# A change to a kernel

A Trainium2 kernel in raw Bass for eight cores. Each change is traced through the code before it is run; then its result is given, and at the end why.

## The inputs

From the reference program:

~~~python
kernel_name = 'mk_seq_postln_d1_jaxref_2048_ff2b0a'
def setup_inputs(seed: int = 0):
    np.random.seed(seed)
    _w = jnp.asarray
    def _L0_attn_setup():
        import jax, jax.numpy as jnp
        import numpy as np
        H = 16
        KVH = 4
        D = 128
        HID = 2048
        EPS = 1e-06
        GROUPS = H // KVH
        def elu_plus_one(x):
            return jax.nn.elu(x) + 1.0
        def _repeat_kv(x, b, s):
            x = x.reshape(b, s, KVH, 1, D)
            x = jnp.broadcast_to(x, (b, s, KVH, GROUPS, D))
            return x.reshape(b, s, H * D)
        def _split_heads(x, b, s, nh):
            return x.reshape(b, s, nh, D).transpose(0, 2, 1, 3)
        key = jax.random.key(seed)
        ks = jax.random.split(key, 8)
        s = 0.02
        return {'hidden_states': jax.random.normal(ks[0], (2, 4096, HID), jnp.float32), 'Wq': jax.random.normal(ks[1], (H * D, HID), jnp.float32) * s, 'bq': jnp.zeros((H * D,), jnp.float32), 'Wk': jax.random.normal(ks[2], (KVH * D, HID), jnp.float32) * s, 'bk': jnp.zeros((KVH * D,), jnp.float32), 'Wv': jax.random.normal(ks[3], (KVH * D, HID), jnp.float32) * s, 'bv': jnp.zeros((KVH * D,), jnp.float32), 'Wo': jax.random.normal(ks[4], (HID, H * D), jnp.float32) * s}
    _L0_attn_in = _L0_attn_setup()
    def _L0_ffn_setup():
        import jax, jax.numpy as jnp
        import numpy as np
        D_MODEL = 2048
        D_FF = 8192
        def absmean_quant(w):
            scale = jnp.mean(jnp.abs(w))
            mask = (jnp.abs(w) >= scale * 0.7).astype(w.dtype)
            return jnp.sign(w) * mask
        key = jax.random.key(seed)
        k_x, k_w1, k_w2 = jax.random.split(key, 3)
        x = jax.random.normal(k_x, (4, 4096, D_MODEL), dtype=jnp.float32)
        w1 = jax.random.normal(k_w1, (D_FF, D_MODEL), dtype=jnp.float32)
        b1 = jnp.zeros((D_FF,), dtype=jnp.float32)
        w2 = jax.random.normal(k_w2, (D_MODEL, D_FF), dtype=jnp.float32)
        b2 = jnp.zeros((D_MODEL,), dtype=jnp.float32)
        return {'x': x, 'w1': w1, 'b1': b1, 'w2': w2, 'b2': b2}
    _L0_ffn_in = _L0_ffn_setup()
    _d = {
        "L0_attn_hidden_states": _L0_attn_in["hidden_states"],
        "L0_attn_Wq": _L0_attn_in["Wq"],
        "L0_attn_bq": _L0_attn_in["bq"],
        "L0_attn_Wk": _L0_attn_in["Wk"],
        "L0_attn_bk": _L0_attn_in["bk"],
        "L0_attn_Wv": _L0_attn_in["Wv"],
        "L0_attn_bv": _L0_attn_in["bv"],
        "L0_attn_Wo": _L0_attn_in["Wo"],
        "L0_ffn_w1": _L0_ffn_in["w1"],
        "L0_ffn_b1": _L0_ffn_in["b1"],
        "L0_ffn_w2": _L0_ffn_in["w2"],
        "L0_ffn_b2": _L0_ffn_in["b2"],
    }
    _x0 = _d["L0_attn_hidden_states"]
    _d["L0_attn_hidden_states"] = jax.random.normal(jax.random.fold_in(jax.random.key(seed), 1), (4, 4096, 2048), dtype=_x0.dtype)
    del _x0
    return _d
~~~

## The kernel

This version passes the check below. Parts that the changes do not touch are left out, as marked.

~~~python
import contextlib
import numpy as np
import concourse.bass as bass
import concourse.mybir as mybir
from concourse.bass_utils import run_bass_kernel_spmd
F32 = mybir.dt.float32
BF16 = mybir.dt.bfloat16
FP8 = mybir.dt.float8e4
AF = mybir.ActivationFunctionType
ALU = mybir.AluOpType
EPS_ATTN = 1e-6
EPS_LN = 1e-5
CBAR = float(np.float32(0.7978845608))
K2048 = CBAR * 2048.0
C24 = float(2.0 ** -24)
C07 = float(np.float32(0.7))
KB = 1024
NSC = 32
NCH = 16
NFC = 64
W_KV0 = 6
NW_KV = 22
NW_Q = 32
NW_WO = 14
NW_ATT = NW_KV + NW_Q
NW_FULL = NW_ATT + NW_WO
NW_HALF = 2 * (128 - NW_FULL)
NW_ALL = NW_FULL + NW_HALF
NW_COL2 = NW_ALL - 64
NU = 64
NU_CL = 4
THR2_QUAD = 58
def w_behind_kv(sc):
    a = sc - W_KV0
    return range(a, a + 1) if 0 <= a < NW_KV else range(0)
def w_behind_q(n):
    return range(NW_KV + n // 2, NW_KV + (n + 1) // 2)
def w_behind_wo(i):
    a = NW_ATT + i // 3
    return range(a, a + 1) if i % 3 == 0 and i < 3 * NW_WO else range(0)
def w_behind_u(u):
    n = THR2_QUAD - 2
    return range(NW_HALF * min(u, n) // n, NW_HALF * min(u + 1, n) // n)
def w_slot(i):
    return i % 2 if i < NW_ATT else (i - NW_ATT) % 3
QORD = [(ic, t) for ic in range(13) for t in range(4)]
QORD += [(ic, t) for t in range(4) for ic in range(13, 16)]
ITEMS = [(0, 0), (0, 1), (1, 0), (1, 1), (0, 2), (0, 3), (1, 2), (1, 3)]
ITEMS += [(c, g) for c in range(2, NCH) for g in range(4)]
LAST = {c: ITEMS.index((c, 3)) for c in range(NCH)}
ENDS = {i: c for c, i in LAST.items()}
WO_BANK = [7, 1, 2, 0]
CL_BANK = [[3, 1, 2, 0], [4, 7, 5, 6], [0, 1, 2, 3], [4, 5, 6, 7]]
F2_BANK = [[4, 5, 6, 7], [0, 1, 2, 3]]
THR1_ITEM = 34
W1_PRE = 4
PRE_ITEM = [48, 52, 56, 60]
W2_PRE = 3
def build_nc():
    nc = bass.Bass("TRN2", target_bir_lowering=False)
    es = contextlib.ExitStack()
    def din(name, shape):
        return nc.dram_tensor(name, shape, F32, kind="ExternalInput").ap()
# ... lines 64 to 70 left out
    w2h = din("w2h", [4, 16, 128, 2048])
# ... lines 72 to 76 left out
    out = nc.dram_tensor("out", [2048, 2048], F32, kind="ExternalOutput").ap()
    x1s = nc.dram_tensor("x1s", [16, 128, 2048], F32, kind="Internal").ap()
    hd = nc.dram_tensor("hd", [2, 2, 128, 64 * 512], BF16, kind="Internal").ap()
    zs = nc.dram_tensor("zs", [16, 128, 2048], F32, kind="Internal").ap()
    w2qd = nc.dram_tensor("w2qd", [4, 128, 64 * 512], FP8, kind="Internal").ap()
    R1 = nc.alloc_sbuf_tensor("R1", [128, 32768], BF16)
    R3 = nc.alloc_sbuf_tensor("R3", [128, 32768], BF16)
    RW = nc.alloc_sbuf_tensor("RW", [128, 16384], BF16)
    MA = nc.alloc_sbuf_tensor("MA", [128, 4096], F32)
    MB = nc.alloc_sbuf_tensor("MB", [128, 4096], F32)
    MC = nc.alloc_sbuf_tensor("MC", [128, 3072], F32)
    r1, r1f = R1.ap(), R1.bitcast(F32).ap()
    r3, r3f, r38 = R3.ap(), R3.bitcast(F32).ap(), R3.bitcast(FP8).ap()
    rw, rwf, rw8 = RW.ap(), RW.bitcast(F32).ap(), RW.bitcast(FP8).ap()
    maf, mab = MA.ap(), MA.bitcast(BF16).ap()
    mbf, mbb, mb8 = MB.ap(), MB.bitcast(BF16).ap(), MB.bitcast(FP8).ap()
    mcf, mcb, mc8 = MC.ap(), MC.bitcast(BF16).ap(), MC.bitcast(FP8).ap()
    ident = nc.alloc_sbuf_tensor("ident", [128, 128], BF16).ap()
    kvsb = nc.alloc_sbuf_tensor("kvsb", [128, 512], BF16).ap()
    ksrep = nc.alloc_sbuf_tensor("ksrep", [128, 512], BF16).ap()
    bq_sb = nc.alloc_sbuf_tensor("bq_sb", [128, 16], F32).ap()
    bq1_sb = nc.alloc_sbuf_tensor("bq1_sb", [128, 16], F32).ap()
    b1_sb = nc.alloc_sbuf_tensor("b1_sb", [128, 64], F32).ap()
    stats = nc.alloc_sbuf_tensor("stats", [128, 8 * 24], F32).ap()
    mv = nc.alloc_sbuf_tensor("mv", [128, 16], F32).ap()
    lnv = nc.alloc_sbuf_tensor("lnv", [128, 8], F32).ap()
    rstd = nc.alloc_sbuf_tensor("rstd", [128, 8], F32).ap()
    thr = nc.alloc_sbuf_tensor("thr", [128, 8], F32).ap()
    c_none = nc.alloc_sbuf_tensor("c_none", [128, 1], F32).ap()
    c_eps_at = nc.alloc_sbuf_tensor("c_eps_at", [128, 1], F32).ap()
    c_eps_ln = nc.alloc_sbuf_tensor("c_eps_ln", [128, 1], F32).ap()
    PBt = [nc.alloc_psum_tensor(f"PB{i}", [128, 512], F32) for i in range(8)]
    PB = [t.ap() for t in PBt]
    PBb = [t.bitcast(BF16).ap() for t in PBt]
    def x_oth(blk, dc):
        return r3[:, blk * 8192 + dc * 512: blk * 8192 + (dc + 1) * 512]
    def x_own(t, dc):
        return r1[:, t * 8192 + dc * 512: t * 8192 + (dc + 1) * 512]
    def x_quarter(blk, q):
        base = r3 if blk < 4 else r1
        o = (blk % 4) * 8192 + q * 2048
        return base[:, o:o + 2048]
    def wk_sb(dc):
        return rw[:, dc * 512:(dc + 1) * 512]
    def wv_sb(dc):
        return rw[:, 8192 + dc * 512: 8192 + (dc + 1) * 512]
    def stage(j):
        return maf[:, j * 2048:(j + 1) * 2048] if j < 2 else mbf[:, 0:2048]
    def wq_sb(ic):
        o = (ic % 3) * 2048
        return mbb[:, o:o + 2048]
    bk1bc, bvbc = mbf[:, 2048:2560], mbf[:, 2560:3072]
    b8t = mb8[:, 8 * KB:10 * KB]
    def kb1(sc):
        return mbf[:, 3072 + (sc % 2) * 512: 3072 + (sc % 2 + 1) * 512]
    def ek(sc):
        return mcf[:, (sc % 2) * 512:(sc % 2 + 1) * 512]
    def sk_sb(sc):
        return mcb[:, 2048 + (sc % 2) * 512: 2048 + (sc % 2 + 1) * 512]
    def sv_sb(sc):
        o = 4096 + (sc % 2) * 516
        return mcb[:, o:o + 516]
    def stage_half(u):
        o = (0, 1024, 3072)[u % 3]
        return mbf[:, o:o + 1024]
# ... lines 142 to 144 left out
    def eq(n):
        return kb1(n)
    def rn(m):
        return ek(m)
    def sq_sb(n):
        return mcb[:, 2048 + (n % 4) * 512: 2048 + (n % 4 + 1) * 512]
    def attn(t, ic):
        return r3[:, t * 8192 + ic * 512: t * 8192 + (ic + 1) * 512]
    def attn_chunk(c, ic):
        o = (c // 4) * 8192 + ic * 512 + (c % 4) * 128
        return r3[:, o:o + 128]
    def x1T_chunk(c, half):
        v = r3.rearrange("p (t dc s) -> p t dc s", t=4, dc=16)
        return v[:, c // 4, half * 8:(half + 1) * 8, (c % 4) * 128:(c % 4 + 1) * 128]
    def wo_sb(ic, g):
        base, o = (rw, 0) if g < 2 else (r1, 0)
        o += ic * 1024 + (g % 2) * 512
        return base[:, o:o + 512]
    def wo_pair(half, pr):
        base, o = (rw, 0) if half == 0 else (r1, 0)
        return base[:, o + pr * 2048: o + (pr + 1) * 2048]
    def yslot(c):
        o = 8192 + (c % 3) * 2048
        return r1f[:, o:o + 2048]
    b2bc = r1f[:, 14336:16384]
    x1bf = mbb[:, 6144:8192]
    def w1q_sb(k):
        return mc8[:, (k % 4) * 2048:(k % 4 + 1) * 2048]
    def zt(i):
        return mcf[:, 2048 + (i % 2) * 512: 2048 + (i % 2 + 1) * 512]
    def w2q_sb(s, g, q):
        if s == 0 and g == 0 and q < W2_PRE:
            return mb8[:, (10 + 2 * q) * KB:(12 + 2 * q) * KB]
        return r38[:, q * 2048:(q + 1) * 2048]
    def w_half_block(fc, hf):
        return w1q_sb(fc)[:, hf * 1024:(hf + 1) * 1024]
    def w_sum(j, i):
        o = (j % 2) * 5120 + i * 1024
        return rw8[:, o:o + 1024]
    def xblk(P, hf, th):
        o = (2 * P + th) * 8192 + hf * 4096
        return r3[:, o:o + 4096]
    def xsum(P, i):
        o = (P * 3 + i) * 4096
        return r1[:, o:o + 4096]
    def tq(u, i):
        o = 2560 + ((u % 2) * 4 + i) * 512
        return rwf[:, o:o + 512]
    def hb(P, half, par):
        base, o = (rw, 13312) if P == 0 else (r1, 30720)
        o += half * 1024 + par * 512
        return base[:, o:o + 512]
    def hb_half(P, half):
        base, o = (rw, 13312) if P == 0 else (r1, 30720)
        return base[:, o + half * 1024: o + (half + 1) * 1024]
    def hid(fc, half):
        if half == 0:
            o = (24576 + fc * 512) if fc < 12 else (fc - 12) * 512 if fc < 60 else 30720 + (fc - 60) * 512
            return r1[:, o:o + 512]
        if fc < 32:
            return rw[:, fc * 512:(fc + 1) * 512]
        return r3[:, 16384 + (fc - 32) * 512: 16384 + (fc - 31) * 512]
    def hid_rows(a, b, half):
        base, o = (r1, (24576 + a * 512) if a < 12 else (a - 12) * 512 if a < 60 else 30720) if half == 0 else (
            (rw, a * 512) if a < 32 else (r3, 16384 + (a - 32) * 512))
        return base[:, o:o + (b - a) * 512]
    def zre(c):
        return stage(c % 3)
    zbuf = stage
    def st(c, g):
        return stats[:, (c % 8) * 24 + g * 6:(c % 8) * 24 + (g + 1) * 6]
    def st_all(c):
        return stats[:, (c % 8) * 24:(c % 8 + 1) * 24]
    def sem(name):
        return es.enter_context(nc.semaphore(name))
    def sems(name, n):
        return [sem(f"{name}{i}") for i in range(n)]
    d_bq, d_b1, d_bk, d_bv, d_b2 = [sem(n) for n in ("d_bq", "d_b1", "d_bk", "d_bv", "d_b2")]
    d_wk, d_wv, d_x0 = sems("d_wk", 4), sems("d_wv", 4), sems("d_x0_", 4)
    d_x = sems("d_x", 8)
    d_st = sems("d_st", 3)
    d_h = sems("d_h", 3)
    d_wq = sems("d_wq", 3)
    d_wo = sems("d_wo", 2)
    d_yi, d_y, d_x1 = sems("d_yi", 3), sems("d_y", 3), sems("d_x1_", 3)
    d_w2s = sems("d_w2s", 2)
    d_hs = sems("d_hs", 4)
    d_ha, d_hb = sems("d_ha", 4), sems("d_hb", 4)
# ... lines 233 to 235 left out
    t_k, t_v, t_kv, t_q, t_n, t_qk, t_wo, t_tr, t_thr, t_cl, t_m, t_w2, t_z = [
        sem(n) for n in ("t_k", "t_v", "t_kv", "t_q", "t_n", "t_qk", "t_wo", "t_tr", "t_thr",
                         "t_cl", "t_m", "t_w2", "t_z")]
    (v_init, v_kb, v_sk, v_sv, v_kvev, v_m, v_sq, v_at, v_y, v_bn, v_ag, v_x1, v_xb, v_thr,
     v_b, v_w1, v_w2, v_z, v_bz, v_ln, v_lt, v_bs, v_q) = [
        sem(n) for n in ("v_init", "v_kb", "v_sk", "v_sv", "v_kvev", "v_m", "v_sq", "v_at", "v_y",
                         "v_bn", "v_ag", "v_x1", "v_xb", "v_thr", "v_b", "v_w1", "v_w2", "v_z",
                         "v_bz", "v_ln", "v_lt", "v_bs", "v_q")]
    a_e, a_abs, a_eq, a_l, a_r, a_x1T, a_ls, a_rs, a_h, a_c, a_ls2, a_rs2 = [
        sem(n) for n in ("a_e", "a_abs", "a_eq", "a_l", "a_r", "a_x1T", "a_ls", "a_rs", "a_h",
                         "a_c", "a_ls2", "a_rs2")]
    p_id, p_b2, p_bs, p_q, p_c = [sem(n) for n in ("p_id", "p_b2", "p_bs", "p_q", "p_c")]
    M1, M4, M5, M6, M7, M2, M3 = range(1, 8)
    def n_m(u, i):
        return 7 * (u - NU_CL) + i
    C1, C4, C5 = 1, 2, 3
    def n_c(u, i):
        return 3 * (u - NU_CL) + i
    VD, VG, VH, VF, VC21, VC12 = range(1, 7)
    def n_q(u, i):
        return 6 * (u - NU_CL) + i
    HF, H21, H12, H22 = range(1, 5)
    def n_h(u, i):
        return 4 * u + i
    def n_hs(j):
        return 16 * (j + 1)
    Q5, Q1, Q6, Q7, Q2 = range(1, 6)
    def n_qs(j, i):
        return 5 * (j - NU_CL // 2) + i
    def n_pc(u):
        return 2 * (u - NU_CL) + 2
    def m_bank(u, i):
        return (n_m(u, i) - 1) % 8
    THR2_BANK = m_bank(THR2_QUAD, M7)
    N_THR = [0, 5, 11]
    N_W = [16 * (1 + sum(w_slot(b) == w_slot(i) for b in range(i))) for i in range(NW_FULL)]
    W_PREV = [max([b for b in range(i) if w_slot(b) == w_slot(i)], default=-1) for i in range(NW_FULL)]
    N_ST = [sum(w_slot(b) == j for b in range(NW_FULL)) for j in range(3)]
    def w_tile(i):
        return w1h[i] if i < 64 else w2h[(i - 64) // 16, (i - 64) % 16]
    def w_half(u):
        return w_tile(NW_FULL + u // 2)[:, (u % 2) * 1024:(u % 2 + 1) * 1024]
    def w1_load_no(k):
        return 16 * (N_ST[k % 2] + k // 2 + 1)
    def w2_load_no(r):
        return 16 * (N_ST[r % 3] + (32 if r % 3 < 2 else 0) + r // 3 + 1)
    def n_zst(i):
        return 16 * (i // 2 + 1)
    def sync_program(e):
# ... lines 285 to 289 left out
        def load_hid(P, half, a, b, signal):
            e.wait_ge(d_hs[2 * P + half], n_hs((b - 1) // 2))
            e.dma_start(out=hid_rows(a, b, half),
                        in_=hd[P, half, :, a * 512:b * 512]).then_inc(signal, 16)
        def load_w(i):
            if W_PREV[i] >= 0:
                e.wait_ge(a_abs, W_PREV[i] + 1)
            e.dma_start(out=stage(w_slot(i)), in_=w_tile(i)).then_inc(d_st[w_slot(i)], 16)
# ... lines 298 to 309 left out
        def load_w1(k):
            if k >= 2:
                e.wait_ge(v_w1, k - 1)
            else:
                e.wait_ge(a_abs, NW_FULL - 1 + k)
            e.dma_start(out=stage(k % 2), in_=w1h[k]).then_inc(d_st[k % 2], 16)
        def load_half(u):
            if u < 2:
                e.wait_ge(a_abs, NW_FULL)
            elif u == 2:
                e.wait_ge(t_tr, 2 * NCH)
            else:
                e.wait_ge(a_abs, NW_FULL + u - 2)
            e.dma_start(out=stage_half(u), in_=w_half(u)).then_inc(d_h[u % 3], 16)
        for k in range(5):
            load_w1(k)
        for h in range(3):
            load_half(h)
        for u in range(NU):
            if 5 + u < NFC and u >= 1:
                load_w1(4 + u)
            for h in w_behind_u(u - 1) if u >= 1 else ():
                if h + 3 < NW_HALF:
                    load_half(h + 3)
            if u == 32:
                load_hid(0, 0, 0, 12, d_ha[0])
        load_w1(NFC - 1)
        def load_w2(r):
            if r < 2:
                e.wait_ge(v_w1, 63 + r)
            elif r == 2:
                e.wait_ge(a_abs, NW_ALL)
            else:
                e.wait_ge(v_w2, r - 2)
            e.dma_start(out=stage(r % 3), in_=w2h[r // 16, r % 16]).then_inc(d_st[r % 3], 16)
        for r in range(3):
            load_w2(r)
        e.wait_ge(t_m, n_m(62, M3))
        load_hid(0, 0, 12, 36, d_ha[1])
        load_w2(3)
        e.wait_ge(t_m, n_m(63, M3))
        load_hid(0, 0, 36, 60, d_ha[2])
        load_w2(4)
        e.wait_ge(d_hs[2], n_hs(31))
        e.wait_ge(d_hs[3], n_hs(31))
        load_hid(0, 0, 60, 64, d_ha[3])
        e.wait_ge(v_q, n_q(63, VC12))
        e.wait_ge(p_c, n_pc(63))
        e.wait_ge(a_h, n_h(63, H22))
        e.wait_ge(d_hs[1], n_hs(31))
        for i in range(4):
            load_w2(5 + i)
            load_hid(0, 1, 16 * i, 16 * i + 16, d_hb[i])
        for r in range(9, 64):
            load_w2(r)
        e.wait_ge(t_z, 28)
        load_hid(1, 0, 0, 12, d_ha[0])
# ... lines 367 to 369 left out
        def reload_w2(g, qt):
            if qt < 3:
                e.wait_ge(t_w2, 15 * (3 + g) + 4 * (qt + 1))
            else:
                e.wait_ge(t_z, 8 * (4 + g))
            e.dma_start(out=r38[:, qt * 8192:(qt + 1) * 8192],
                        in_=w2qd[g, :, qt * 8192:(qt + 1) * 8192]).then_inc(d_w2l[qt], 16)
# ... lines 377 to 387 left out
    def gpsimd_program(e):
# ... lines 389 to 431 left out
        def sum_block(j, i):
            a11, a12 = w_half_block(2 * j, 0), w_half_block(2 * j, 1)
            a21, a22 = w_half_block(2 * j + 1, 0), w_half_block(2 * j + 1, 1)
            if i == Q5:
                e.wait_ge(v_w1, 2 * j + 1)
                if j >= 4:
                    e.wait_ge(t_m, n_m(2 * (j - 2) + 1, M3))
                e.tensor_tensor(w_sum(j, 0), a11, a12, ALU.add, saturate=False).then_inc(p_q)
            else:
                if i == Q1:
                    e.wait_ge(v_w1, 2 * j + 2)
                x, y, op, k = {Q1: (a11, a22, ALU.add, 1), Q6: (a21, a11, ALU.subtract, 2),
                               Q7: (a12, a22, ALU.subtract, 3), Q2: (a21, a22, ALU.add, 4)}[i]
                e.tensor_tensor(w_sum(j, k), x, y, op, saturate=False).then_inc(p_q)
        def last_sums(u):
            e.wait_ge(v_q, n_q(u, VC12))
            e.tensor_tensor(tq(u, 3), tq(u, 3), tq(u, 2), ALU.add).then_inc(p_c)
            e.wait_ge(p_c, n_pc(u) - 1)
            e.tensor_tensor(tq(u, 3), tq(u, 3), tq(u, 1), ALU.subtract).then_inc(p_c)
        for i in (Q5, Q1, Q6, Q7, Q2):
            sum_block(2, i)
        for u in range(NU_CL, NU):
            j, P = u // 2, u % 2
            if u > NU_CL:
                last_sums(u - 1)
            if j + 1 < 32:
                for i in (Q5,) if P == 0 else (Q1, Q6, Q7, Q2):
                    sum_block(j + 1, i)
        last_sums(NU - 1)
        def store_w2(g, q):
            e.wait_ge(v_w2, g * 16 + q + 1)
            e.dma_start(out=w2qd[g, :, q * 2048:(q + 1) * 2048],
                        in_=w2q_sb(0, g, q)).then_inc(d_w2s[g % 2], 16)
        def store_z(s, g, c):
            i = s * 32 + g * 8 + c
            e.wait_ge(v_z, i + 1)
            e.dma_start(out=zs[s * 8 + c, :, g * 512:(g + 1) * 512], in_=zt(i)).then_inc(d_zs[i % 2], 16)
# ... lines 469 to 503 left out
    def tensor_program(e):
        def kv_products(sc):
            e.wait_ge(v_sk, sc + 1)
            e.wait_ge(v_sv, sc + 1)
            for h in range(4):
                ins = e.matmul(PB[4 + h][:, 0:129], sk_sb(sc)[:, h * 128:(h + 1) * 128],
                               sv_sb(sc)[:, h * 129:(h + 1) * 129],
                               start=(sc == 0), stop=(sc == NSC - 1))
            ins.then_inc(t_kv)
# ... lines 513 to 575 left out
        def threshold(no, bank):
            e.wait_ge(v_thr, N_THR[no] + no + 2)
            e.matmul(PB[bank][:, 0:1], ones, thr[:, 6:7], start=True, stop=True).then_inc(t_thr)
# ... lines 579 to 622 left out
        def product(u, i, w, x):
            for dc in range(8):
                ins = e.matmul(PB[m_bank(u, i)], w[:, dc * 128:(dc + 1) * 128], x[:, dc * 512:(dc + 1) * 512],
                               start=(dc == 0), stop=(dc == 7))
            ins.then_inc(t_m)
        for u in range(NU_CL, NU):
            j, P = u // 2, u % 2
            first = u == NU_CL
            if u == THR2_QUAD:
                e.wait_ge(v_q, n_q(u - 1, VH))
                threshold(1, THR2_BANK)
            if P == 0:
                e.wait_ge(p_q, n_qs(j, Q1))
            if u < NU_CL + 2:
                e.wait_ge(v_bs, 2 * P + 2)
            if first:
                e.wait_ge(a_h, 12)
            elif u >= NU_CL + 2:
                e.wait_ge(v_q, n_q(u - 2, VC12))
            product(u, M1, w_sum(j, 1), xsum(P, 0))
            if u < NU_CL + 2:
                e.wait_ge(v_bs, 4 + 2 * P + 2)
            if not first:
                e.wait_ge(a_c, n_c(u - 1, C1))
            product(u, M4, w_half_block(2 * j + 1, 1), xblk(P, 1, 0))
            if not first:
                e.wait_ge(a_c, n_c(u - 1, C4))
            product(u, M5, w_sum(j, 0), xblk(P, 1, 1))
            if P == 0:
                e.wait_ge(p_q, n_qs(j, Q6))
            if u < NU_CL + 2:
                e.wait_ge(p_bs, P + 1)
            if not first:
                e.wait_ge(a_c, n_c(u - 1, C5))
            product(u, M6, w_sum(j, 2), xsum(P, 1))
            if P == 0:
                e.wait_ge(p_q, n_qs(j, Q7))
            if u == THR2_QUAD:
                e.wait_ge(v_thr, N_THR[2])
            if first:
                e.wait_ge(a_h, 16)
            else:
                e.wait_ge(v_q, n_q(u - 1, VH))
            product(u, M7, w_sum(j, 3), xsum(P, 2))
            if P == 0:
                e.wait_ge(p_q, n_qs(j, Q2))
            if not first:
                e.wait_ge(v_q, n_q(u - 1, VF))
            product(u, M2, w_sum(j, 4), xblk(P, 0, 0))
            if not first:
                e.wait_ge(v_q, n_q(u - 1, VC21))
            product(u, M3, w_half_block(2 * j, 0), xblk(P, 0, 1))
        for s in range(2):
            for g in range(4 if s == 0 else 3):
                for P in range(2):
                    p = s * 8 + 2 * g + P
                    for q in range(16):
# ... lines 680 to 688 left out
                        for j in range(4):
                            fc = 4 * q + j
                            for cc in range(4):
                                if fc == 0:
                                    if p >= 2:
                                        e.wait_ge(v_z, 4 * (p - 2) + cc + 1)
                                    elif p == 0:
                                        e.wait_ge(v_q, n_q(62, VC12))
                                        e.wait_ge(a_c, n_c(63, C5))
                                    elif cc == 0:
                                        e.wait_ge(v_q, n_q(63, VC12))
                                ins = e.matmul(PB[F2_BANK[P][cc]], hid(fc, P)[:, cc * 128:(cc + 1) * 128],
                                               w2q_sb(s, g, q)[:, j * 512:(j + 1) * 512],
                                               start=(fc == 0), stop=(fc == 63))
# ... lines 703 to 718 left out
    def vector_program(e):
# ... lines 720 to 750 left out
        def normalise(m):
            e.wait_ge(t_qk, m + 1)
            e.wait_ge(a_r, m + 1)
            e.tensor_tensor(attn(QORD[m][1], QORD[m][0]), PB[3 + m % 2], rn(m), ALU.mult).then_inc(v_at)
        e.wait_ge(v_sv, NSC)
        for n, (ic, t) in enumerate(QORD):
# ... lines 757 to 761 left out
            e.scalar_tensor_tensor(sq_sb(n), PB[n % 3], bq1_sb[:, ic:ic + 1], eq(n),
                                   ALU.add, ALU.max).then_inc(v_sq)
            if n >= 3:
                normalise(n - 3)
        normalise(61)
        def make_threshold(no):
            b = N_THR[no] + no
            if no == 0:
                e.wait_ge(a_abs, 64)
                res = wres[:, 0:64]
                e.tensor_scalar(res, wsum[:, 0:64], -K2048, None, ALU.add).then_inc(v_thr)
            else:
                nf = NW_FULL - 64
                res = wres
                e.wait_ge(a_abs, NW_ALL)
                e.tensor_scalar(res[:, 0:nf], wsum[:, 64:NW_FULL], -K2048, None, ALU.add).then_inc(v_thr)
                e.tensor_scalar(res[:, nf:], wsum[:, NW_FULL:], -K2048 / 2, None, ALU.add).then_inc(v_thr)
            e.wait_ge(v_thr, b + 1)
            e.reduce_sum(thr[:, 6:7], res, mybir.AxisListType.X).then_inc(v_thr)
            e.wait_ge(t_thr, no + 1)
            bank = 4 if no == 0 else THR2_BANK
            e.tensor_scalar(thr[:, 4:5], PB[bank][:, 0:1], C24, CBAR, ALU.mult, ALU.add).then_inc(v_thr)
            e.wait_ge(v_thr, b + 3)
            e.tensor_scalar(thr[:, 2 * no + 1:2 * no + 2], thr[:, 4:5], C07, None, ALU.mult).then_inc(v_thr)
            e.wait_ge(v_thr, b + 4)
            e.tensor_scalar(thr[:, 2 * no:2 * no + 1], thr[:, 2 * no + 1:2 * no + 2], -1.0, None,
                            ALU.mult).then_inc(v_thr)
            e.wait_ge(v_thr, b + 5)
        def ternary(dst, src, no, nb, signal):
            if nb >= 1:
                e.wait_ge(*last_tern[0])
            e.tensor_single_scalar(b8t, src, thr[:, 2 * no:2 * no + 1], ALU.is_le,
                                   saturate=False).then_inc(v_b)
            e.wait_ge(v_b, nb + 1)
            e.scalar_tensor_tensor(dst, src, thr[:, 2 * no + 1:2 * no + 2], b8t,
                                   ALU.is_ge, ALU.subtract, saturate=False).then_inc(signal)
        last_tern = [None]
        def tern_w1(k):
            e.wait_ge(d_st[k % 2], w1_load_no(k))
            if 4 <= k < 8:
                e.wait_ge(t_cl, 8 * (k // 2 - 1))
            elif k >= 8:
                e.wait_ge(t_m, n_m(2 * (k // 2 - 2) + 1, M3))
            ternary(w1q_sb(k), stage(k % 2), 0, k, v_w1)
            last_tern[0] = (v_w1, k + 1)
        def tern_w2(g, q):
            r = g * 16 + q
            e.wait_ge(d_st[r % 3], w2_load_no(r))
            if g >= 1:
                if q == 0:
                    e.wait_ge(d_w2s[(g - 1) % 2], 256 * ((g - 1) // 2 + 1))
                if q < 15:
                    e.wait_ge(t_w2, 15 * (g - 1) + q + 1)
                else:
                    e.wait_ge(t_z, 8 * g)
            elif q == 0:
                e.wait_ge(a_abs, NW_ALL)
            elif q == W2_PRE:
                e.wait_ge(t_m, n_m(62, M3))
            ternary(w2q_sb(0, g, q), stage(r % 3), 1, 64 + r, v_w2)
            last_tern[0] = (v_w2, r + 1)
        def bn_item(j):
            c, g = ITEMS[j]
            e.wait_ge(v_y, j + 1)
            e.bn_stats(st(c, g), yslot(c)[:, g * 512:(g + 1) * 512]).then_inc(v_bn)
            if j in ENDS:
                e.wait_ge(v_bn, j + 1)
                if c >= 2:
                    e.wait_ge(a_rs, c - 1)
                e.bn_aggr(mv[:, 2 * (c % 2):2 * (c % 2) + 2], st_all(c)).then_inc(v_ag)
        def finish_chunk(c):
            e.wait_ge(a_rs, c + 1)
            e.tensor_scalar(yslot(c), yslot(c), mv[:, 2 * (c % 2):2 * (c % 2) + 1],
                            rstd[:, c % 2:c % 2 + 1], ALU.subtract, ALU.mult).then_inc(v_x1)
            e.wait_ge(v_x1, c + 1)
            if c >= 1:
                e.wait_ge(t_tr, 2 * c)
            else:
                e.wait_ge(v_sq, 64)
            e.tensor_copy(x1bf, yslot(c)).then_inc(v_xb)
        for i, (c, g) in enumerate(ITEMS):
# ... lines 843 to 852 left out
                bn_item(i - 1)
            if i - 2 in ENDS:
                finish_chunk(ENDS[i - 2])
            if i == THR1_ITEM - 1:
                make_threshold(0)
            if i in PRE_ITEM:
                tern_w1(PRE_ITEM.index(i))
        bn_item(63)
# ... lines 861 to 871 left out
        for P in range(2):
            e.wait_ge(t_cl, 12 + 4 * P)
            e.wait_ge(p_bs, P + 1)
            e.tensor_tensor(xblk(P, 0, 1), xblk(P, 0, 1), xblk(P, 1, 1), ALU.subtract).then_inc(v_bs)
            e.tensor_tensor(xblk(P, 1, 0), xblk(P, 1, 0), xblk(P, 0, 0), ALU.subtract).then_inc(v_bs)
        def sum_c12(u):
            e.wait_ge(t_m, n_m(u, M3))
            e.tensor_tensor(tq(u, 2), PB[m_bank(u, M3)], tq(u, 2), ALU.add).then_inc(v_q)
        for u in range(NU_CL, NU):
            j, P = u // 2, u % 2
            if u > NU_CL:
                sum_c12(u - 1)
            if u == THR2_QUAD:
                make_threshold(1)
            if j + 1 < 32:
                tern_w1(2 * (j + 1) + P)
            elif u == NU - 1:
                tern_w2(0, 0)
            e.wait_ge(a_c, n_c(u, C5))
            if u >= NU_CL + 2:
                e.wait_ge(a_h, n_h(u - 2, H22))
            e.tensor_tensor(tq(u, 3), tq(u, 1), tq(u, 2), ALU.subtract).then_inc(v_q)
            e.wait_ge(v_q, n_q(u, VD))
            e.tensor_tensor(tq(u, 0), tq(u, 0), tq(u, 3), ALU.add).then_inc(v_q)
            e.wait_ge(t_m, n_m(u, M6))
            e.wait_ge(v_q, n_q(u, VG))
            e.tensor_tensor(tq(u, 3), PB[m_bank(u, M6)], tq(u, 0), ALU.add).then_inc(v_q)
            e.wait_ge(t_m, n_m(u, M7))
            e.wait_ge(v_q, n_q(u, VH))
            e.tensor_tensor(tq(u, 0), PB[m_bank(u, M7)], tq(u, 0), ALU.add).then_inc(v_q)
            e.wait_ge(t_m, n_m(u, M2))
            e.tensor_tensor(tq(u, 1), PB[m_bank(u, M2)], tq(u, 1), ALU.add).then_inc(v_q)
        sum_c12(NU - 1)
        for q in range(1, W2_PRE):
            tern_w2(0, q)
        def evict_z(s, g, c):
            i = s * 32 + g * 8 + c
            e.wait_ge(t_z, i + 1)
            e.wait_ge(d_zt[i % 2], 16 * (i // 2 + 1))
            e.tensor_tensor(zt(i), PB[F2_BANK[c // 4][c % 4]], zt(i), ALU.add).then_inc(v_z)
            e.wait_ge(v_z, i + 1)
            e.bn_stats(st(c, g), zt(i)).then_inc(v_bz)
        def aggregate(s):
            e.wait_ge(v_bz, 32 * (s + 1))
            e.wait_ge(a_rs, NCH)
            for c in range(8):
                e.bn_aggr(mv[:, 2 * c:2 * c + 2], st_all(c)).then_inc(v_lt)
# ... lines 919 to 957 left out
    def scalar_program(e):
        def abs_tile(i):
            j = w_slot(i)
            e.wait_ge(d_st[j], N_W[i])
            e.activation(stage(j), stage(j), AF.Abs, accum_out=wsum[:, i:i + 1]).then_inc(a_abs)
        def abs_half(u):
            e.wait_ge(d_h[u % 3], 16 * (u // 3 + 1))
            i = NW_FULL + u
            e.activation(stage_half(u), stage_half(u), AF.Abs, accum_out=wsum[:, i:i + 1]).then_inc(a_abs)
# ... lines 967 to 974 left out
        def inverse(m):
            e.wait_ge(t_n, m + 1)
            if m >= 2:
                e.wait_ge(v_at, m - 1)
            else:
                e.wait_ge(v_sk, NSC)
            e.activation(rn(m), PB[5 + m % 2], AF.Ln, bias=c_eps_at).then_inc(a_l)
            e.wait_ge(a_l, m + 1)
            e.activation(rn(m), rn(m), AF.Exp, scale=-1.0).then_inc(a_r)
# ... lines 984 to 997 left out
        def chunk_rstd(c):
            e.wait_ge(v_ag, c + 1)
            if c >= 2:
                e.wait_ge(v_x1, c - 1)
            if c >= 1:
                e.wait_ge(a_rs, c)
            e.activation(lnv[:, c % 2:c % 2 + 1], mv[:, 2 * (c % 2) + 1:2 * (c % 2) + 2], AF.Ln,
                         bias=c_eps_ln).then_inc(a_ls)
            e.wait_ge(a_ls, c + 1)
            e.activation(rstd[:, c % 2:c % 2 + 1], lnv[:, c % 2:c % 2 + 1], AF.Exp,
                         scale=-0.5).then_inc(a_rs)
        def evict_x1T(c):
            for half in range(2):
                e.wait_ge(t_tr, 2 * c + half + 1)
                e.activation(x1T_chunk(c, half),
                             PBb[5 + half].rearrange("p (dc s) -> p dc s", dc=8),
                             AF.Copy).then_inc(a_x1T)
# ... lines 1015 to 1022 left out
        def rstd_all():
            e.wait_ge(v_lt, 8)
            e.wait_ge(v_x1, NCH)
            e.activation(lnv, mv.rearrange("p (c two) -> p c two", two=2)[:, :, 1], AF.Ln,
                         bias=c_eps_ln).then_inc(a_ls2)
            e.wait_ge(a_ls2, 1)
            e.activation(rstd, lnv, AF.Exp, scale=-0.5).then_inc(a_rs2)
        def load_x1r(s, g, c):
            i = s * 32 + g * 8 + c
            if i == 0:
                for j in range(3):
                    e.wait_ge(d_x1[j], 16 * (6 if j == 0 else 5))
                e.wait_ge(v_thr, N_THR[2])
            if i >= 2:
                e.wait_ge(d_zs[i % 2], n_zst(i - 2))
                e.wait_ge(v_bz, i - 1)
            e.dma_start(out=zt(i), in_=x1s[s * 8 + c, :, g * 512:(g + 1) * 512]).then_inc(d_zt[i % 2], 16)
        def store_hid(u, half):
            j, P = u // 2, u % 2
            e.wait_ge(a_h, n_h(u, H21 if half == 0 else H22))
            e.dma_start(out=hd[P, half, :, 2 * j * 512:(2 * j + 2) * 512],
                        in_=hb_half(P, half)).then_inc(d_hs[2 * P + half], 16)
        def gelu(u, half, par, src):
            j, P = u // 2, u % 2
            if j == 0 and P == 1:
                e.wait_ge(p_b2, NCH)
            if j >= 1 and par == 0:
                e.wait_ge(d_hs[2 * P + half], n_hs(j - 1))
            e.activation(hb(P, half, par), src, AF.Gelu,
                         bias=b1_sb[:, 2 * j + par:2 * j + par + 1]).then_inc(a_h)
# ... lines 1053 to 1062 left out
                abs_half(h)
        def copy_product(u, i, k, slot):
            e.wait_ge(t_m, n_m(u, i))
            if u >= NU_CL + 2 and k != C1:
                e.wait_ge(p_c, n_pc(u - 2))
            if u >= NU_CL + 2:
                e.wait_ge(a_h, n_h(u - 2, H22))
            e.activation(tq(u, slot), PB[m_bank(u, i)], AF.Copy).then_inc(a_c)
        for u in range(NU_CL, NU):
            halves = list(w_behind_u(u))
# ... lines 1073 to 1080 left out
            copy_product(u, M4, C4, 1)
            copy_product(u, M5, C5, 2)
            if u > NU_CL:
                e.wait_ge(p_c, n_pc(u - 1))
                gelu(u - 1, 1, 1, tq(u - 1, 3))
            for h in halves[1:]:
                abs_half(h)
            if u > NU_CL:
                store_hid(u - 1, 1)
            e.wait_ge(v_q, n_q(u, VF))
            gelu(u, 0, 0, tq(u, 0))
            e.wait_ge(v_q, n_q(u, VC21))
            gelu(u, 0, 1, tq(u, 1))
        store_hid(NU - 1, 0)
        e.wait_ge(v_q, n_q(NU - 1, VC12))
        gelu(NU - 1, 1, 0, tq(NU - 1, 2))
        e.wait_ge(p_c, n_pc(NU - 1))
        gelu(NU - 1, 1, 1, tq(NU - 1, 3))
        store_hid(NU - 1, 1)
        for g in range(4):
            for c in range(8):
# ... lines 1102 to 1136 left out
_NC_CACHE = {}
# ... lines 1138 to 1140 left out
    def f32(a):
        return np.asarray(a, dtype=np.float32)
    def contig(a):
        return np.ascontiguousarray(a)
# ... lines 1145 to 1179 left out
~~~

## The check

Each version is built for the chip and then run in the instruction-level simulator with its race detector on. The run must end, and the outputs must be finite and agree with the reference within bounds. A version can fail by a data race, a semaphore race, a deadlock, NaN or inf, wrong values, a read of memory that it has not written, or a refusal by the build. The simulator fills memory that was never written with NaN and refuses most reads of bytes that still belong to an earlier tile. The race detector takes semaphore waits and drains, with what follows from them, as order. Queue order serves between TensorE's matmuls and transposes, except in the row-tile case below; on another engine it does not order a compute instruction's write after an earlier compute instruction's read, whatever the distance. It also counts as data races, when nothing orders them, two engines on one PSUM bank and 32-partition quadrant, reads included; two matmuls from different row tiles of one tiling mode into one bank and quadrant; and two Pool instructions in which different Q7 cores both read or both write the same 16 partitions, the cores being counted from each operand's start partition. A wait on an engine's compute instruction covers its earlier compute instructions. Most reads of SBUF or PSUM bytes last written under another tensor's name are refused, padding included.

## Change 1, to the kernel above

~~~diff
--- before.py
+++ after.py
@@ -19,9 +19,9 @@
 NCH = 16
 NFC = 64
 W_KV0 = 6
-NW_KV = 22
+NW_KV = 26
 NW_Q = 32
-NW_WO = 14
+NW_WO = 16
 NW_ATT = NW_KV + NW_Q
 NW_FULL = NW_ATT + NW_WO
 NW_HALF = 2 * (128 - NW_FULL)
@@ -29,7 +29,7 @@
 NW_COL2 = NW_ALL - 64
 NU = 64
 NU_CL = 4
-THR2_QUAD = 58
+THR2_QUAD = 38
 def w_behind_kv(sc):
     a = sc - W_KV0
     return range(a, a + 1) if 0 <= a < NW_KV else range(0)
@@ -52,10 +52,11 @@
 WO_BANK = [7, 1, 2, 0]
 CL_BANK = [[3, 1, 2, 0], [4, 7, 5, 6], [0, 1, 2, 3], [4, 5, 6, 7]]
 F2_BANK = [[4, 5, 6, 7], [0, 1, 2, 3]]
-THR1_ITEM = 34
+THR1_ITEM = 30
 W1_PRE = 4
 PRE_ITEM = [48, 52, 56, 60]
-W2_PRE = 3
+PRE2_QUAD = [40, 43, 46, 49, 52, 55, 58]
+W2_PRE = 7
 def build_nc():
     nc = bass.Bass("TRN2", target_bir_lowering=False)
     es = contextlib.ExitStack()
@@ -174,7 +175,8 @@
         return mcf[:, 2048 + (i % 2) * 512: 2048 + (i % 2 + 1) * 512]
     def w2q_sb(s, g, q):
         if s == 0 and g == 0 and q < W2_PRE:
-            return mb8[:, (10 + 2 * q) * KB:(12 + 2 * q) * KB]
+            o = 2 * q * KB if q < 4 else (2 + 2 * q) * KB
+            return mb8[:, o:o + 2 * KB]
         return r38[:, q * 2048:(q + 1) * 2048]
     def w_half_block(fc, hf):
         return w1q_sb(fc)[:, hf * 1024:(hf + 1) * 1024]
@@ -224,6 +226,7 @@
     d_x = sems("d_x", 8)
     d_st = sems("d_st", 3)
     d_h = sems("d_h", 3)
+    d_s7, d_mc = sem("d_s7"), sem("d_mc")
     d_wq = sems("d_wq", 3)
     d_wo = sems("d_wo", 2)
     d_yi, d_y, d_x1 = sems("d_yi", 3), sems("d_y", 3), sems("d_x1_", 3)
@@ -244,16 +247,16 @@
     a_e, a_abs, a_eq, a_l, a_r, a_x1T, a_ls, a_rs, a_h, a_c, a_ls2, a_rs2 = [
         sem(n) for n in ("a_e", "a_abs", "a_eq", "a_l", "a_r", "a_x1T", "a_ls", "a_rs", "a_h",
                          "a_c", "a_ls2", "a_rs2")]
-    p_id, p_b2, p_bs, p_q, p_c = [sem(n) for n in ("p_id", "p_b2", "p_bs", "p_q", "p_c")]
+    p_id, p_b2, p_bs, p_q = [sem(n) for n in ("p_id", "p_b2", "p_bs", "p_q")]
     M1, M4, M5, M6, M7, M2, M3 = range(1, 8)
     def n_m(u, i):
         return 7 * (u - NU_CL) + i
     C1, C4, C5 = 1, 2, 3
     def n_c(u, i):
         return 3 * (u - NU_CL) + i
-    VD, VG, VH, VF, VC21, VC12 = range(1, 7)
+    VF1, VF2, VH1, VF, VC21, VH2, VC12, VC22 = range(1, 9)
     def n_q(u, i):
-        return 6 * (u - NU_CL) + i
+        return 8 * (u - NU_CL) + i
     HF, H21, H12, H22 = range(1, 5)
     def n_h(u, i):
         return 4 * u + i
@@ -262,14 +265,13 @@
     Q5, Q1, Q6, Q7, Q2 = range(1, 6)
     def n_qs(j, i):
         return 5 * (j - NU_CL // 2) + i
-    def n_pc(u):
-        return 2 * (u - NU_CL) + 2
     def m_bank(u, i):
         return (n_m(u, i) - 1) % 8
     THR2_BANK = m_bank(THR2_QUAD, M7)
     N_THR = [0, 5, 11]
     N_W = [16 * (1 + sum(w_slot(b) == w_slot(i) for b in range(i))) for i in range(NW_FULL)]
     W_PREV = [max([b for b in range(i) if w_slot(b) == w_slot(i)], default=-1) for i in range(NW_FULL)]
+    W_LAST = [max(b for b in range(NW_FULL) if w_slot(b) == j) for j in range(3)]
     N_ST = [sum(w_slot(b) == j for b in range(NW_FULL)) for j in range(3)]
     def w_tile(i):
         return w1h[i] if i < 64 else w2h[(i - 64) // 16, (i - 64) % 16]
@@ -277,8 +279,19 @@
         return w_tile(NW_FULL + u // 2)[:, (u % 2) * 1024:(u % 2 + 1) * 1024]
     def w1_load_no(k):
         return 16 * (N_ST[k % 2] + k // 2 + 1)
+    w2_slot7 = r1f[:, 12288:14336]
+    def w2_stage(r):
+        if r < W2_PRE:
+            return w2_slot7
+        j = (r - W2_PRE) % 3
+        return maf[:, j * 2048:(j + 1) * 2048] if j < 2 else mcf[:, 0:2048]
+    def w2_signal(r):
+        return d_s7 if r < W2_PRE else (d_st[0], d_st[1], d_mc)[(r - W2_PRE) % 3]
     def w2_load_no(r):
-        return 16 * (N_ST[r % 3] + (32 if r % 3 < 2 else 0) + r // 3 + 1)
+        if r < W2_PRE:
+            return 16 * (r + 1)
+        j = (r - W2_PRE) % 3
+        return 16 * ((N_ST[j] + 32 if j < 2 else 0) + (r - W2_PRE) // 3 + 1)
     def n_zst(i):
         return 16 * (i // 2 + 1)
     def sync_program(e):
@@ -311,7 +324,7 @@
             if k >= 2:
                 e.wait_ge(v_w1, k - 1)
             else:
-                e.wait_ge(a_abs, NW_FULL - 1 + k)
+                e.wait_ge(a_abs, W_LAST[k] + 1)
             e.dma_start(out=stage(k % 2), in_=w1h[k]).then_inc(d_st[k % 2], 16)
         def load_half(u):
             if u < 2:
@@ -325,42 +338,45 @@
             load_w1(k)
         for h in range(3):
             load_half(h)
+        def load_w2(r):
+            if r == 0:
+                e.wait_ge(d_x1[2], 16 * 5)
+            elif r < W2_PRE or r >= W2_PRE + 3:
+                e.wait_ge(v_w2, r if r < W2_PRE else r - 2)
+            elif r < W2_PRE + 2:
+                e.wait_ge(v_w1, 63 + r - W2_PRE)
+            else:
+                e.wait_ge(t_m, n_m(63, M3))
+                e.wait_ge(p_q, n_qs(31, Q2))
+            e.dma_start(out=w2_stage(r), in_=w2h[r // 16, r % 16]).then_inc(w2_signal(r), 16)
         for u in range(NU):
             if 5 + u < NFC and u >= 1:
                 load_w1(4 + u)
             for h in w_behind_u(u - 1) if u >= 1 else ():
                 if h + 3 < NW_HALF:
                     load_half(h + 3)
-            if u == 32:
-                load_hid(0, 0, 0, 12, d_ha[0])
+            if u in PRE2_QUAD:
+                load_w2(PRE2_QUAD.index(u))
         load_w1(NFC - 1)
-        def load_w2(r):
-            if r < 2:
-                e.wait_ge(v_w1, 63 + r)
-            elif r == 2:
-                e.wait_ge(a_abs, NW_ALL)
-            else:
-                e.wait_ge(v_w2, r - 2)
-            e.dma_start(out=stage(r % 3), in_=w2h[r // 16, r % 16]).then_inc(d_st[r % 3], 16)
-        for r in range(3):
-            load_w2(r)
+        load_w2(W2_PRE)
+        load_w2(W2_PRE + 1)
+        e.wait_ge(v_w2, W2_PRE)
+        load_hid(0, 0, 0, 12, d_ha[0])
         e.wait_ge(t_m, n_m(62, M3))
         load_hid(0, 0, 12, 36, d_ha[1])
-        load_w2(3)
         e.wait_ge(t_m, n_m(63, M3))
+        load_w2(W2_PRE + 2)
         load_hid(0, 0, 36, 60, d_ha[2])
-        load_w2(4)
         e.wait_ge(d_hs[2], n_hs(31))
         e.wait_ge(d_hs[3], n_hs(31))
         load_hid(0, 0, 60, 64, d_ha[3])
-        e.wait_ge(v_q, n_q(63, VC12))
-        e.wait_ge(p_c, n_pc(63))
+        e.wait_ge(v_q, n_q(63, VC22))
         e.wait_ge(a_h, n_h(63, H22))
         e.wait_ge(d_hs[1], n_hs(31))
         for i in range(4):
-            load_w2(5 + i)
+            load_w2(W2_PRE + 3 + i)
             load_hid(0, 1, 16 * i, 16 * i + 16, d_hb[i])
-        for r in range(9, 64):
+        for r in range(W2_PRE + 7, 64):
             load_w2(r)
         e.wait_ge(t_z, 28)
         load_hid(1, 0, 0, 12, d_ha[0])
@@ -443,21 +459,13 @@
                 x, y, op, k = {Q1: (a11, a22, ALU.add, 1), Q6: (a21, a11, ALU.subtract, 2),
                                Q7: (a12, a22, ALU.subtract, 3), Q2: (a21, a22, ALU.add, 4)}[i]
                 e.tensor_tensor(w_sum(j, k), x, y, op, saturate=False).then_inc(p_q)
-        def last_sums(u):
-            e.wait_ge(v_q, n_q(u, VC12))
-            e.tensor_tensor(tq(u, 3), tq(u, 3), tq(u, 2), ALU.add).then_inc(p_c)
-            e.wait_ge(p_c, n_pc(u) - 1)
-            e.tensor_tensor(tq(u, 3), tq(u, 3), tq(u, 1), ALU.subtract).then_inc(p_c)
         for i in (Q5, Q1, Q6, Q7, Q2):
             sum_block(2, i)
         for u in range(NU_CL, NU):
             j, P = u // 2, u % 2
-            if u > NU_CL:
-                last_sums(u - 1)
             if j + 1 < 32:
                 for i in (Q5,) if P == 0 else (Q1, Q6, Q7, Q2):
                     sum_block(j + 1, i)
-        last_sums(NU - 1)
         def store_w2(g, q):
             e.wait_ge(v_w2, g * 16 + q + 1)
             e.dma_start(out=w2qd[g, :, q * 2048:(q + 1) * 2048],
@@ -629,7 +637,7 @@
             j, P = u // 2, u % 2
             first = u == NU_CL
             if u == THR2_QUAD:
-                e.wait_ge(v_q, n_q(u - 1, VH))
+                e.wait_ge(v_q, n_q(u - 1, VH1))
                 threshold(1, THR2_BANK)
             if P == 0:
                 e.wait_ge(p_q, n_qs(j, Q1))
@@ -638,12 +646,13 @@
             if first:
                 e.wait_ge(a_h, 12)
             elif u >= NU_CL + 2:
-                e.wait_ge(v_q, n_q(u - 2, VC12))
+                e.wait_ge(v_q, n_q(u - 2, VC22))
             product(u, M1, w_sum(j, 1), xsum(P, 0))
             if u < NU_CL + 2:
                 e.wait_ge(v_bs, 4 + 2 * P + 2)
             if not first:
                 e.wait_ge(a_c, n_c(u - 1, C1))
+                e.wait_ge(v_q, n_q(u - 1, VF2))
             product(u, M4, w_half_block(2 * j + 1, 1), xblk(P, 1, 0))
             if not first:
                 e.wait_ge(a_c, n_c(u - 1, C4))
@@ -654,6 +663,7 @@
                 e.wait_ge(p_bs, P + 1)
             if not first:
                 e.wait_ge(a_c, n_c(u - 1, C5))
+                e.wait_ge(v_q, n_q(u - 1, VF1))
             product(u, M6, w_sum(j, 2), xsum(P, 1))
             if P == 0:
                 e.wait_ge(p_q, n_qs(j, Q7))
@@ -662,7 +672,7 @@
             if first:
                 e.wait_ge(a_h, 16)
             else:
-                e.wait_ge(v_q, n_q(u - 1, VH))
+                e.wait_ge(v_q, n_q(u - 1, VH1))
             product(u, M7, w_sum(j, 3), xsum(P, 2))
             if P == 0:
                 e.wait_ge(p_q, n_qs(j, Q2))
@@ -670,7 +680,7 @@
                 e.wait_ge(v_q, n_q(u - 1, VF))
             product(u, M2, w_sum(j, 4), xblk(P, 0, 0))
             if not first:
-                e.wait_ge(v_q, n_q(u - 1, VC21))
+                e.wait_ge(v_q, n_q(u - 1, VH2))
             product(u, M3, w_half_block(2 * j, 0), xblk(P, 0, 1))
         for s in range(2):
             for g in range(4 if s == 0 else 3):
@@ -693,10 +703,10 @@
                                     if p >= 2:
                                         e.wait_ge(v_z, 4 * (p - 2) + cc + 1)
                                     elif p == 0:
-                                        e.wait_ge(v_q, n_q(62, VC12))
                                         e.wait_ge(a_c, n_c(63, C5))
+                                        e.wait_ge(v_q, n_q(63, VF2) if cc else n_q(62, VC22))
                                     elif cc == 0:
-                                        e.wait_ge(v_q, n_q(63, VC12))
+                                        e.wait_ge(v_q, n_q(63, VC22))
                                 ins = e.matmul(PB[F2_BANK[P][cc]], hid(fc, P)[:, cc * 128:(cc + 1) * 128],
                                                w2q_sb(s, g, q)[:, j * 512:(j + 1) * 512],
                                                start=(fc == 0), stop=(fc == 63))
@@ -764,7 +774,7 @@
             if n >= 3:
                 normalise(n - 3)
         normalise(61)
-        def make_threshold(no):
+        def begin_threshold(no):
             b = N_THR[no] + no
             if no == 0:
                 e.wait_ge(a_abs, 64)
@@ -778,6 +788,8 @@
                 e.tensor_scalar(res[:, nf:], wsum[:, NW_FULL:], -K2048 / 2, None, ALU.add).then_inc(v_thr)
             e.wait_ge(v_thr, b + 1)
             e.reduce_sum(thr[:, 6:7], res, mybir.AxisListType.X).then_inc(v_thr)
+        def finish_threshold(no):
+            b = N_THR[no] + no
             e.wait_ge(t_thr, no + 1)
             bank = 4 if no == 0 else THR2_BANK
             e.tensor_scalar(thr[:, 4:5], PB[bank][:, 0:1], C24, CBAR, ALU.mult, ALU.add).then_inc(v_thr)
@@ -796,17 +808,19 @@
             e.scalar_tensor_tensor(dst, src, thr[:, 2 * no + 1:2 * no + 2], b8t,
                                    ALU.is_ge, ALU.subtract, saturate=False).then_inc(signal)
         last_tern = [None]
+        n_tern = [0]
         def tern_w1(k):
             e.wait_ge(d_st[k % 2], w1_load_no(k))
             if 4 <= k < 8:
                 e.wait_ge(t_cl, 8 * (k // 2 - 1))
             elif k >= 8:
                 e.wait_ge(t_m, n_m(2 * (k // 2 - 2) + 1, M3))
-            ternary(w1q_sb(k), stage(k % 2), 0, k, v_w1)
+            ternary(w1q_sb(k), stage(k % 2), 0, n_tern[0], v_w1)
             last_tern[0] = (v_w1, k + 1)
+            n_tern[0] += 1
         def tern_w2(g, q):
             r = g * 16 + q
-            e.wait_ge(d_st[r % 3], w2_load_no(r))
+            e.wait_ge(w2_signal(r), w2_load_no(r))
             if g >= 1:
                 if q == 0:
                     e.wait_ge(d_w2s[(g - 1) % 2], 256 * ((g - 1) // 2 + 1))
@@ -818,8 +832,9 @@
                 e.wait_ge(a_abs, NW_ALL)
             elif q == W2_PRE:
                 e.wait_ge(t_m, n_m(62, M3))
-            ternary(w2q_sb(0, g, q), stage(r % 3), 1, 64 + r, v_w2)
+            ternary(w2q_sb(0, g, q), w2_stage(r), 1, n_tern[0], v_w2)
             last_tern[0] = (v_w2, r + 1)
+            n_tern[0] += 1
         def bn_item(j):
             c, g = ITEMS[j]
             e.wait_ge(v_y, j + 1)
@@ -853,8 +868,10 @@
                 bn_item(i - 1)
             if i - 2 in ENDS:
                 finish_chunk(ENDS[i - 2])
-            if i == THR1_ITEM - 1:
-                make_threshold(0)
+            if i == THR1_ITEM - 2:
+                begin_threshold(0)
+            if i == THR1_ITEM + 1:
+                finish_threshold(0)
             if i in PRE_ITEM:
                 tern_w1(PRE_ITEM.index(i))
         bn_item(63)
@@ -874,34 +891,40 @@
             e.wait_ge(p_bs, P + 1)
             e.tensor_tensor(xblk(P, 0, 1), xblk(P, 0, 1), xblk(P, 1, 1), ALU.subtract).then_inc(v_bs)
             e.tensor_tensor(xblk(P, 1, 0), xblk(P, 1, 0), xblk(P, 0, 0), ALU.subtract).then_inc(v_bs)
-        def sum_c12(u):
+        def sum_m3(u):
             e.wait_ge(t_m, n_m(u, M3))
             e.tensor_tensor(tq(u, 2), PB[m_bank(u, M3)], tq(u, 2), ALU.add).then_inc(v_q)
+            e.wait_ge(v_q, n_q(u, VH2))
+            e.tensor_tensor(tq(u, 0), PB[m_bank(u, M3)], tq(u, 0), ALU.add).then_inc(v_q)
         for u in range(NU_CL, NU):
             j, P = u // 2, u % 2
             if u > NU_CL:
-                sum_c12(u - 1)
+                sum_m3(u - 1)
             if u == THR2_QUAD:
-                make_threshold(1)
+                finish_threshold(1)
             if j + 1 < 32:
                 tern_w1(2 * (j + 1) + P)
-            elif u == NU - 1:
-                tern_w2(0, 0)
-            e.wait_ge(a_c, n_c(u, C5))
+            e.wait_ge(a_c, n_c(u, C4))
+            e.wait_ge(t_m, n_m(u, M5))
             if u >= NU_CL + 2:
                 e.wait_ge(a_h, n_h(u - 2, H22))
-            e.tensor_tensor(tq(u, 3), tq(u, 1), tq(u, 2), ALU.subtract).then_inc(v_q)
-            e.wait_ge(v_q, n_q(u, VD))
-            e.tensor_tensor(tq(u, 0), tq(u, 0), tq(u, 3), ALU.add).then_inc(v_q)
+            e.tensor_tensor(tq(u, 3), tq(u, 1), PB[m_bank(u, M5)], ALU.subtract).then_inc(v_q)
+            e.wait_ge(v_q, n_q(u, VF1))
+            e.tensor_tensor(tq(u, 3), PB[m_bank(u, M1)], tq(u, 3), ALU.add).then_inc(v_q)
             e.wait_ge(t_m, n_m(u, M6))
-            e.wait_ge(v_q, n_q(u, VG))
-            e.tensor_tensor(tq(u, 3), PB[m_bank(u, M6)], tq(u, 0), ALU.add).then_inc(v_q)
+            e.tensor_tensor(tq(u, 0), PB[m_bank(u, M6)], tq(u, 0), ALU.add).then_inc(v_q)
             e.wait_ge(t_m, n_m(u, M7))
-            e.wait_ge(v_q, n_q(u, VH))
-            e.tensor_tensor(tq(u, 0), PB[m_bank(u, M7)], tq(u, 0), ALU.add).then_inc(v_q)
+            e.wait_ge(v_q, n_q(u, VF2))
+            e.tensor_tensor(tq(u, 3), PB[m_bank(u, M7)], tq(u, 3), ALU.add).then_inc(v_q)
             e.wait_ge(t_m, n_m(u, M2))
             e.tensor_tensor(tq(u, 1), PB[m_bank(u, M2)], tq(u, 1), ALU.add).then_inc(v_q)
-        sum_c12(NU - 1)
+            e.wait_ge(v_q, n_q(u, VH1))
+            e.tensor_tensor(tq(u, 0), tq(u, 0), PB[m_bank(u, M2)], ALU.subtract).then_inc(v_q)
+            if u == THR2_QUAD - 1:
+                begin_threshold(1)
+            if u in PRE2_QUAD:
+                tern_w2(0, PRE2_QUAD.index(u))
+        sum_m3(NU - 1)
         for q in range(1, W2_PRE):
             tern_w2(0, q)
         def evict_z(s, g, c):
@@ -1063,8 +1086,6 @@
                 abs_half(h)
         def copy_product(u, i, k, slot):
             e.wait_ge(t_m, n_m(u, i))
-            if u >= NU_CL + 2 and k != C1:
-                e.wait_ge(p_c, n_pc(u - 2))
             if u >= NU_CL + 2:
                 e.wait_ge(a_h, n_h(u - 2, H22))
             e.activation(tq(u, slot), PB[m_bank(u, i)], AF.Copy).then_inc(a_c)
@@ -1081,21 +1102,21 @@
             copy_product(u, M4, C4, 1)
             copy_product(u, M5, C5, 2)
             if u > NU_CL:
-                e.wait_ge(p_c, n_pc(u - 1))
-                gelu(u - 1, 1, 1, tq(u - 1, 3))
+                e.wait_ge(v_q, n_q(u - 1, VC22))
+                gelu(u - 1, 1, 1, tq(u - 1, 0))
             for h in halves[1:]:
                 abs_half(h)
             if u > NU_CL:
                 store_hid(u - 1, 1)
             e.wait_ge(v_q, n_q(u, VF))
-            gelu(u, 0, 0, tq(u, 0))
+            gelu(u, 0, 0, tq(u, 3))
             e.wait_ge(v_q, n_q(u, VC21))
             gelu(u, 0, 1, tq(u, 1))
         store_hid(NU - 1, 0)
         e.wait_ge(v_q, n_q(NU - 1, VC12))
         gelu(NU - 1, 1, 0, tq(NU - 1, 2))
-        e.wait_ge(p_c, n_pc(NU - 1))
-        gelu(NU - 1, 1, 1, tq(NU - 1, 3))
+        e.wait_ge(v_q, n_q(NU - 1, VC22))
+        gelu(NU - 1, 1, 1, tq(NU - 1, 0))
         store_hid(NU - 1, 1)
         for g in range(4):
             for c in range(8):
~~~

### Trace

1. Hunks, in order.
- Constants: NW_KV 26, NW_WO 16, so NW_ATT 58, NW_FULL 74, NW_HALF 108. THR2_QUAD 38, THR1_ITEM 30, PRE2_QUAD added, W2_PRE 7.
- `w2q_sb`: seven early blocks in mb8. New semaphores d_s7 and d_mc.
- p_c and `n_pc` removed; the v_q numbering becomes eight per quad. W_LAST added.
- `w2_slot7`, `w2_stage`, `w2_signal`, `w2_load_no`: new staging for the w2 tiles.
- sync: the load_w1 wait, `load_w2`, and the places of the hid loads.
- gpsimd: `last_sums` removed.
- tensor: bank-release waits renumbered or added.
- vector: threshold split in two, n_tern counter, `sum_m3`, a new chain over tq and PSUM, early `tern_w2` calls.
- scalar: p_c waits removed, gelu sources swapped between tq slots 3 and 0.

2. Abs schedule. `w_behind_u` spreads 108 halves over 36 quads, three each, the last at u = 35. `begin_threshold(1)` runs at the end of vector quad 37 and waits for a_abs at 182. The sync loop loads halves up to h+3 = 107 by its iteration 36. These counts can be met.

3. Threshold counts. No. 0 raises v_thr to 5. No. 1 has b = 6: two tensor_scalars bring 7, reduce_sum brings 8, and the matmul waits for 5+1+2 = 8. Then `finish_threshold(1)` brings 9, 10, 11, and N_THR[2] = 11. THR2_BANK is m_bank(38, M7) = 242 % 8 = 2. The previous user of bank 2 has number 235, which is M6 of quad 37, and the matmul waits for VH1(37), its reader. Closed. For no. 0, a_abs 64 needs tile 63, which sits behind Wo item 15, before item 28. The tensor-side call for no. 0 is in left-out lines.

4. Bank reuse at distance eight. M1(u) follows M3(u-2) and waits for VC22(u-2). M4 follows M1(u-1): C1 and VF2. M5 follows M4(u-1): C4. M6 follows M5(u-1): C5 and VF1. M7 follows M6(u-1): VH1. M2 follows M7(u-1): VF. M3 follows M2(u-1): VH2, which comes after VC21. Each TensorE write comes after every reader of the older product. Closed for the writes.

5. Can ScalarE and VectorE be in one bank together? Two banks have new double readers of both kinds: M1 (copy C1, then VF2) and M5 (copy C5 and VF1). For M1, vector waits `e.wait_ge(a_c, n_c(u, C4))`, and C4 follows C1 on scalar, so VF2 is ordered.
For M5 at u = 4: n_m(4, M5) = 3, bank 2. Scalar runs `copy_product(u, M5, C5, 2)`, which waits for t_m 3 and reads PB[2], raising a_c to 3. Vector waits for a_c at 2 (C4) and t_m at 3, then runs `e.tensor_tensor(tq(u, 3), tq(u, 1), PB[m_bank(u, M5)], ALU.subtract)`, reading PB[2]. Neither waits for the other: C5 waits for nothing from VF1, and VF1 asks only for C4. Both are released by the same t_m increment. The PSUM page of the Trainium skill states that two engines on one bank and quadrant collide, reads against reads included. The old line waited for C5; the new one does not. A data race, in every quad from the first.

6. Who orders the write of tq(u, 2) before its read? C5 writes it on scalar. `sum_m3(u)` reads it after `e.wait_ge(t_m, n_m(u, M3))` only. The products M6, M7, M2, M3 of quad u wait for C5(u-1), not C5(u). For u = 4, M3 waits for none of quad 4's copies. Between VF1 and `sum_m3` vector waits for v_q, t_m and ternary inputs; the printed lines hold no a_c at n_c(u, C5). So this read after a write is also unordered, a second race, though in time the copy would normally be finished.

7. Slots of tq. `tq(u, 3)` is written by VF1 after a_h at H22(u-2), so the gelu that read it two quads back is over. `tq(u, 0)` gets C1, then VH1, VH2, VC22, and gelu(u, 1, 1) reads it after VC22. C1(u+2) waits for H22(u). With eight increments per quad, VF1 to VC22, the order of issue is VF1, VF2, VH1, VF, VC21, VH2, then two in `sum_m3`, matching the names. The algebra comes out as C11 = M1+M7-(M5-M4) in tq 3 and C22 = M1+M6-M2+M3 in tq 0. Closed.

8. Early w2 blocks: q = 0 to 3 take mb8 bytes 0 to 8K, q = 4 to 6 take 10K to 16K, and b8t keeps 8K to 10K between them. The halves staged there are all read once a_abs reaches NW_ALL, which `tern_w2(0, 0)` waits for. Loads: sync iteration 43 waits for v_w2 1, raised by vector quad 40. No cycle is found there: load_w1(47) needs v_w1 46, raised by tern_w1(45) in vector quad 43, past that ternary.

9. The loop after the quads is unchanged: `for q in range(1, W2_PRE): tern_w2(0, q)`. PRE2_QUAD has already handled q = 0 to 6, so q = 1 to 6 run twice. The second pass reads `w2_slot7`, r1 elements 24576 to 28671, while `load_hid(0, 0, 0, 12, d_ha[0])` writes r1 24576 to 30719 once v_w2 is 7. Nothing in the printed vector lines waits for d_ha. Also, after the repeat of q = 1, last_tern is (v_w2, 2), long met, so the next write of b8t is not held behind the preceding read. v_w2 runs six too high and blocks 1 to 6 would be overwritten with wrong data. This breaks the order and then the values, but only after quad 63.

10. Ranking. The bank conflict of step 5 is met first, in quad 4, with one increment releasing both readers. The unordered tq(u, 2) read follows in the same quad. The repeated ternaries come much later, and their wrong values would show only at the end. No printed wait makes a deadlock come earlier. The forecast is a data race: ScalarE and VectorE reading the PSUM bank of M5 together.

Verdict before the run: it fails with a data race (chance of passing: 2 in 100).

### Result

The version failed with a data race.

~~~text
PsumBankConflict: PSUM bank conflict (core 0): DVE READ(PB2) and the earlier Activation READ(PB2) both use PSUM bank 2, partitions 0-31, and nothing orders them: the earlier instruction is Activation instruction #402 and engine DVE is only synchronized with Activation instructions through #401.
Prior Instruction I-6083 : ACT Activation out=[dt.float32@RW_set+3584:[[8192, 128], [1, 512]]] in=[dt.float32@PB2_set:[[512, 128], [1, 512]], 0, 1, 0] func=ActivationFunctionType.Copy  update:S[a_c]++1
Current Instruction I-2800 : DVE TensorTensor out=[dt.float32@RW_set+4096:[[8192, 128], [1, 512]]] in=[dt.float32@RW_set+3072:[[8192, 128], [1, 512]], dt.float32@PB2_set:[[512, 128], [1, 512]]] op=AluOpType.subtract  update:S[v_q]++1
~~~

## Trying a fix

Step 5 found it: Activation #402, I-6083, is C5 reading PB2; DVE I-2800 is VF1, whose C4 wait reaches only #401. Waiting for C5 orders both reads, and step 6's `tq(u, 2)` too. Step 9's repeated loop is removed.

~~~diff
--- before.py
+++ after.py
@@ -905,5 +905,5 @@
             if j + 1 < 32:
                 tern_w1(2 * (j + 1) + P)
-            e.wait_ge(a_c, n_c(u, C4))
+            e.wait_ge(a_c, n_c(u, C5))
             e.wait_ge(t_m, n_m(u, M5))
             if u >= NU_CL + 2:
@@ -926,6 +926,4 @@
                 tern_w2(0, PRE2_QUAD.index(u))
         sum_m3(NU - 1)
-        for q in range(1, W2_PRE):
-            tern_w2(0, q)
         def evict_z(s, g, c):
             i = s * 32 + g * 8 + c
~~~

C5 waits only for the M5 product and an older gelu, so VF1 can wait for it without a cycle, and `sum_m3` then follows the write of `tq(u, 2)`. Without the loop, each early w2 block raises v_w2 once and slot 7 is free at seven. The remaining risk is in left-out lines: the ternaries from `W2_PRE` on, and the last reloads into `stage(2)`, which now shares bytes with early blocks. Chance of passing: 77 in 100.

The patched version passed the check.

The run confirms the patched version as a whole, though not on a chip. Waiting for C5 cures the fault: it restores the order between the two readers of the bank. It gives up the overlap of the first subtraction with the copy of M5. The kept `e.wait_ge(t_m, n_m(u, M5))` is redundant, as C5 waited for that count. The loop's removal was not tested alone, and the remarks on the later ternaries and reloads guessed at left-out lines.

## Why change 1 failed

The rule is in the check's text and the PSUM page of the Trainium skill: two engines on one bank and quadrant collide, reads included. Before the change, vector waited for C5 and read the SBUF copy, so the bank had no second reader. The page reports such read pairs on trn2 raising `PSUM_COLLISION`, mostly with wrong data; a chip would be at risk whenever the two reads overlap. This kernel on a chip: not run.

The trace in hindsight. The forecast was right, and step 5 decided it. Step 7 takes the C1 copy into `tq(u, 0)` from left-out lines, and step 3 marks its own gap, the first threshold matmul.

The failing run does not test step 6 or step 9. The C5 wait closes the first and the patched version drops the loop of the second; how either would have failed alone is not run.

To carry over. When a vector operand moves from an SBUF copy to the PSUM bank it was copied from, check that a wait orders the vector read and the copy, in one direction or the other, since two engines reading one bank and quadrant at once collide, and that no later reader of the copy relied on the old wait.
